# Finer embedding pipeline (four units per tile instead of two halves), regrouped batch order in scratch, and a tower padded to full 128-partition operands

A Trainium2 kernel in raw Bass, reviewed for correctness before it was run.

## The reference

~~~python
import numpy as np
import jax
import jax.numpy as jnp
def _softmax(x, axis=-1):
    return jax.nn.softmax(x, axis=axis)
def _gelu(x):
    return jax.nn.gelu(x, approximate=True)
def _silu(x):
    return jax.nn.silu(x)
def _sigmoid(x):
    return jax.nn.sigmoid(x)
def _layernorm(x, axis=-1, eps=1e-05):
    m = jnp.mean(x, axis=axis, keepdims=True)
    v = jnp.var(x, axis=axis, keepdims=True)
    return (x - m) / jnp.sqrt(v + eps)
def _scatter_add(tgt, idx, src, axis=0):
    return tgt.at[idx].add(src)
def _segment_sum(src, seg, n):
    return jax.ops.segment_sum(src, seg, n)
kernel_name = 'mk_dlrm_tower_d1_rec_r8_a10dfa'
def setup_inputs(seed: int=0):
    np.random.seed(seed)
    _w = jnp.asarray
    def _rec_inputs():
        import jax
        import jax.numpy as jnp
        _tk = jax.random.key(seed)
        dense_ctx = jax.random.normal(jax.random.fold_in(_tk, 190), (1024, 16), jnp.float32)
        ids = jnp.stack([jax.random.randint(jax.random.fold_in(_tk, 200 + f), (1024,), 0, v, jnp.int32) for f, v in enumerate([12500, 125000, 125000, 12500, 1250, 125000, 1250, 1000, 1000, 12500, 1000, 1000, 12500, 1250, 1000, 1250, 1000, 125000, 1250, 1250, 125000, 1000, 125000, 1250, 1000, 12500, 1000, 1250, 1250, 1250, 1250, 125000])], axis=1)
        tbl_0 = 0.05 * jax.random.normal(jax.random.fold_in(_tk, 500 + 0), (12500, 32), jnp.float32)
        tbl_1 = 0.05 * jax.random.normal(jax.random.fold_in(_tk, 500 + 1), (125000, 32), jnp.float32)
        tbl_2 = 0.05 * jax.random.normal(jax.random.fold_in(_tk, 500 + 2), (125000, 32), jnp.float32)
        tbl_3 = 0.05 * jax.random.normal(jax.random.fold_in(_tk, 500 + 3), (12500, 32), jnp.float32)
        tbl_4 = 0.05 * jax.random.normal(jax.random.fold_in(_tk, 500 + 4), (1250, 32), jnp.float32)
        tbl_5 = 0.05 * jax.random.normal(jax.random.fold_in(_tk, 500 + 5), (125000, 32), jnp.float32)
        tbl_6 = 0.05 * jax.random.normal(jax.random.fold_in(_tk, 500 + 6), (1250, 32), jnp.float32)
        tbl_7 = 0.05 * jax.random.normal(jax.random.fold_in(_tk, 500 + 7), (1000, 32), jnp.float32)
        tbl_8 = 0.05 * jax.random.normal(jax.random.fold_in(_tk, 500 + 8), (1000, 32), jnp.float32)
        tbl_9 = 0.05 * jax.random.normal(jax.random.fold_in(_tk, 500 + 9), (12500, 32), jnp.float32)
        tbl_10 = 0.05 * jax.random.normal(jax.random.fold_in(_tk, 500 + 10), (1000, 32), jnp.float32)
        tbl_11 = 0.05 * jax.random.normal(jax.random.fold_in(_tk, 500 + 11), (1000, 32), jnp.float32)
        tbl_12 = 0.05 * jax.random.normal(jax.random.fold_in(_tk, 500 + 12), (12500, 32), jnp.float32)
        tbl_13 = 0.05 * jax.random.normal(jax.random.fold_in(_tk, 500 + 13), (1250, 32), jnp.float32)
        tbl_14 = 0.05 * jax.random.normal(jax.random.fold_in(_tk, 500 + 14), (1000, 32), jnp.float32)
        tbl_15 = 0.05 * jax.random.normal(jax.random.fold_in(_tk, 500 + 15), (1250, 32), jnp.float32)
        tbl_16 = 0.05 * jax.random.normal(jax.random.fold_in(_tk, 500 + 16), (1000, 32), jnp.float32)
        tbl_17 = 0.05 * jax.random.normal(jax.random.fold_in(_tk, 500 + 17), (125000, 32), jnp.float32)
        tbl_18 = 0.05 * jax.random.normal(jax.random.fold_in(_tk, 500 + 18), (1250, 32), jnp.float32)
        tbl_19 = 0.05 * jax.random.normal(jax.random.fold_in(_tk, 500 + 19), (1250, 32), jnp.float32)
        tbl_20 = 0.05 * jax.random.normal(jax.random.fold_in(_tk, 500 + 20), (125000, 32), jnp.float32)
        tbl_21 = 0.05 * jax.random.normal(jax.random.fold_in(_tk, 500 + 21), (1000, 32), jnp.float32)
        tbl_22 = 0.05 * jax.random.normal(jax.random.fold_in(_tk, 500 + 22), (125000, 32), jnp.float32)
        tbl_23 = 0.05 * jax.random.normal(jax.random.fold_in(_tk, 500 + 23), (1250, 32), jnp.float32)
        tbl_24 = 0.05 * jax.random.normal(jax.random.fold_in(_tk, 500 + 24), (1000, 32), jnp.float32)
        tbl_25 = 0.05 * jax.random.normal(jax.random.fold_in(_tk, 500 + 25), (12500, 32), jnp.float32)
        tbl_26 = 0.05 * jax.random.normal(jax.random.fold_in(_tk, 500 + 26), (1000, 32), jnp.float32)
        tbl_27 = 0.05 * jax.random.normal(jax.random.fold_in(_tk, 500 + 27), (1250, 32), jnp.float32)
        tbl_28 = 0.05 * jax.random.normal(jax.random.fold_in(_tk, 500 + 28), (1250, 32), jnp.float32)
        tbl_29 = 0.05 * jax.random.normal(jax.random.fold_in(_tk, 500 + 29), (1250, 32), jnp.float32)
        tbl_30 = 0.05 * jax.random.normal(jax.random.fold_in(_tk, 500 + 30), (1250, 32), jnp.float32)
        tbl_31 = 0.05 * jax.random.normal(jax.random.fold_in(_tk, 500 + 31), (125000, 32), jnp.float32)
        _rk = jax.random.fold_in(_tk, 7)
        W_top1 = 0.0606339 * jax.random.normal(jax.random.fold_in(_tk, 801), (272, 512), jnp.float32)
        W_top2 = 0.0441942 * jax.random.normal(jax.random.fold_in(_tk, 802), (512, 256), jnp.float32)
        W_top3 = 0.0625 * jax.random.normal(jax.random.fold_in(_tk, 803), (256, 1), jnp.float32)
        b_top1 = jnp.zeros((512,), jnp.float32)
        b_top2 = jnp.zeros((256,), jnp.float32)
        return (dense_ctx, ids, tbl_0, tbl_1, tbl_2, tbl_3, tbl_4, tbl_5, tbl_6, tbl_7, tbl_8, tbl_9, tbl_10, tbl_11, tbl_12, tbl_13, tbl_14, tbl_15, tbl_16, tbl_17, tbl_18, tbl_19, tbl_20, tbl_21, tbl_22, tbl_23, tbl_24, tbl_25, tbl_26, tbl_27, tbl_28, tbl_29, tbl_30, tbl_31, W_top1, b_top1, W_top2, b_top2, W_top3)
    dense_ctx, ids, tbl_0, tbl_1, tbl_2, tbl_3, tbl_4, tbl_5, tbl_6, tbl_7, tbl_8, tbl_9, tbl_10, tbl_11, tbl_12, tbl_13, tbl_14, tbl_15, tbl_16, tbl_17, tbl_18, tbl_19, tbl_20, tbl_21, tbl_22, tbl_23, tbl_24, tbl_25, tbl_26, tbl_27, tbl_28, tbl_29, tbl_30, tbl_31, W_top1, b_top1, W_top2, b_top2, W_top3 = _rec_inputs()
    def _L0_rec_setup():
        import jax, jax.numpy as jnp
        import numpy as np
        B, N, K = (256, 32, 32)
        CIN_SIZE = [128, 128]
        key = jax.random.key(seed)
        k1, k2, k3 = jax.random.split(key, 3)
        inputs = jax.random.normal(k1, (B, N, K), dtype=jnp.float32)
        W0 = jax.random.normal(k2, (N * N, CIN_SIZE[0]), dtype=jnp.float32) * 0.04
        W1 = jax.random.normal(k3, (N * CIN_SIZE[0], CIN_SIZE[1]), dtype=jnp.float32) * 0.02
        return {'inputs': inputs, 'W0': W0, 'W1': W1}
    _L0_rec_all = _L0_rec_setup()
    _L0_rec_in = {k: v for k, v in _L0_rec_all.items() if k in ('W0', 'W1')}
    del _L0_rec_all
    return {'dense_ctx': dense_ctx, 'ids': ids, 'tbl_0': tbl_0, 'tbl_1': tbl_1, 'tbl_2': tbl_2, 'tbl_3': tbl_3, 'tbl_4': tbl_4, 'tbl_5': tbl_5, 'tbl_6': tbl_6, 'tbl_7': tbl_7, 'tbl_8': tbl_8, 'tbl_9': tbl_9, 'tbl_10': tbl_10, 'tbl_11': tbl_11, 'tbl_12': tbl_12, 'tbl_13': tbl_13, 'tbl_14': tbl_14, 'tbl_15': tbl_15, 'tbl_16': tbl_16, 'tbl_17': tbl_17, 'tbl_18': tbl_18, 'tbl_19': tbl_19, 'tbl_20': tbl_20, 'tbl_21': tbl_21, 'tbl_22': tbl_22, 'tbl_23': tbl_23, 'tbl_24': tbl_24, 'tbl_25': tbl_25, 'tbl_26': tbl_26, 'tbl_27': tbl_27, 'tbl_28': tbl_28, 'tbl_29': tbl_29, 'tbl_30': tbl_30, 'tbl_31': tbl_31, 'W_top1': W_top1, 'b_top1': b_top1, 'W_top2': W_top2, 'b_top2': b_top2, 'W_top3': W_top3, 'L0_rec_W0': _L0_rec_in['W0'], 'L0_rec_W1': _L0_rec_in['W1']}
def reference(dense_ctx, ids, tbl_0, tbl_1, tbl_2, tbl_3, tbl_4, tbl_5, tbl_6, tbl_7, tbl_8, tbl_9, tbl_10, tbl_11, tbl_12, tbl_13, tbl_14, tbl_15, tbl_16, tbl_17, tbl_18, tbl_19, tbl_20, tbl_21, tbl_22, tbl_23, tbl_24, tbl_25, tbl_26, tbl_27, tbl_28, tbl_29, tbl_30, tbl_31, W_top1, b_top1, W_top2, b_top2, W_top3, L0_rec_W0, L0_rec_W1):
    import jax
    import jax.numpy as jnp
    def _L0_rec_ref(inputs, W0, W1):
        import jax, jax.numpy as jnp
        import numpy as np
        B, N, K = (256, 32, 32)
        CIN_SIZE = [128, 128]
        b, n, k = inputs.shape
        x = inputs
        res = []
        for W in (W0, W1):
            prev = x.shape[1]
            z = jnp.einsum('bhd,bmd->bhmd', inputs, x).reshape(b, n * prev, k)
            x = jnp.einsum('bpd,pj->bjd', z, W)
            res.append(x)
        out = jnp.sum(jnp.concatenate(res, axis=1), axis=-1)
        return out
    e = jnp.stack([tbl_0[ids[:, 0]], tbl_1[ids[:, 1]], tbl_2[ids[:, 2]], tbl_3[ids[:, 3]], tbl_4[ids[:, 4]], tbl_5[ids[:, 5]], tbl_6[ids[:, 6]], tbl_7[ids[:, 7]], tbl_8[ids[:, 8]], tbl_9[ids[:, 9]], tbl_10[ids[:, 10]], tbl_11[ids[:, 11]], tbl_12[ids[:, 12]], tbl_13[ids[:, 13]], tbl_14[ids[:, 14]], tbl_15[ids[:, 15]], tbl_16[ids[:, 16]], tbl_17[ids[:, 17]], tbl_18[ids[:, 18]], tbl_19[ids[:, 19]], tbl_20[ids[:, 20]], tbl_21[ids[:, 21]], tbl_22[ids[:, 22]], tbl_23[ids[:, 23]], tbl_24[ids[:, 24]], tbl_25[ids[:, 25]], tbl_26[ids[:, 26]], tbl_27[ids[:, 27]], tbl_28[ids[:, 28]], tbl_29[ids[:, 29]], tbl_30[ids[:, 30]], tbl_31[ids[:, 31]]], axis=1)
    z = _L0_rec_ref(e, L0_rec_W0, L0_rec_W1)
    z = z.reshape(z.shape[0], -1)
    h = jnp.concatenate([z, dense_ctx], axis=1)
    h = jnp.maximum(h @ W_top1 + b_top1, 0.0)
    h = jnp.maximum(h @ W_top2 + b_top2, 0.0)
    y = h @ W_top3
    return y
_drawn_inputs = setup_inputs
def setup_inputs(seed=0):
    import zlib
    import numpy as np
    out = dict(_drawn_inputs(seed))
    spreads = {'b_top1': (0.0, 0.1), 'b_top2': (0.0, 0.1)}
    factors = {'tbl_0': 4.61,
     'tbl_1': 4.969,
     'tbl_2': 4.815,
     'tbl_3': 5.208,
     'tbl_4': 4.885,
     'tbl_5': 4.97,
     'tbl_6': 4.971,
     'tbl_7': 5.186,
     'tbl_8': 5.024,
     'tbl_9': 4.932,
     'tbl_10': 4.631,
     'tbl_11': 5.052,
     'tbl_12': 5.215,
     'tbl_13': 4.79,
     'tbl_14': 4.898,
     'tbl_15': 4.766,
     'tbl_16': 5.259,
     'tbl_17': 5.055,
     'tbl_18': 5.463,
     'tbl_19': 5.092,
     'tbl_20': 4.78,
     'tbl_21': 4.988,
     'tbl_22': 5.023,
     'tbl_23': 5.026,
     'tbl_24': 5.037,
     'tbl_25': 4.935,
     'tbl_26': 4.587,
     'tbl_27': 5.153,
     'tbl_28': 5.121,
     'tbl_29': 5.042,
     'tbl_30': 4.735,
     'tbl_31': 4.638,
     'L0_rec_W1': 8.0}
    for name, (base, spread) in spreads.items():
        noise = np.random.default_rng([zlib.crc32(name.encode()), seed]).standard_normal(out[name].shape)
        drawn = base * np.exp(spread * noise) if base else spread * noise
        out[name] = jnp.asarray(drawn.astype(out[name].dtype))
    for name, factor in factors.items():
        out[name] = (out[name] * factor).astype(out[name].dtype)
    return out
~~~

## The kernel before

This version passed the check below.

~~~python
import concourse.bass as bass
from concourse import mybir
from contextlib import ExitStack
import itertools
F32 = mybir.dt.float32
F32R = mybir.dt.float32r
I32 = mybir.dt.int32
ALU = mybir.AluOpType
ACT = mybir.ActivationFunctionType
AX = mybir.AxisListType
P = 128
N_FIELDS = 32
DIM = 32
SHIFTS = 4
NQ = 4
DUPS = 16
ROWS = N_FIELDS + DUPS
def factors(h, s, t):
    a, b = t // 2, t % 2
    return (h + 4 - 4 * a) % N_FIELDS, (h + 4 + s + 8 * b) % N_FIELDS
def dlrm_cin_tower(nc, dense_t, ids, bases, table, w_top1, vec_in, w_top2, w0_pairs, w0_rest, w1, scratch, out):
    F, D, J = N_FIELDS, DIM, P
    B = out.shape[0]
    ND, H1, H2 = dense_t.shape[0], w_top1.shape[1], w_top2.shape[1]
    TILES = B // P
    BANK = 512
    CHUNKS = P * D // BANK
    TOTAL = TILES * CHUNKS
    PAIRS = TOTAL // 2
    COLS = P * D
    BC = BANK // D
    GU = BC // NQ
    KT1 = 2
    N1, N2 = H1 // P, H2 // P
    WHOLE = 2
    SPLIT = SHIFTS - WHOLE
    RING = 5
    ZB = 3
    RUN = COLS // NQ
    HALVES = 2
    HG = P // NQ // HALVES
    EARLY = 1
    RING16 = 4
    GROUP = 4
    LEAD = 6
    ctx = ExitStack()
    with ctx:
        def sb(name, shape, dt=F32):
            return ctx.enter_context(nc.sbuf_tensor(name, shape, dt))
        def ps(name, shape):
            return ctx.enter_context(nc.psum_tensor(name, shape, F32))
        def sem(name):
            return ctx.enter_context(nc.semaphore(name))
        ident = sb("ident", [P, P])
        idc = sb("idc", [P, TILES, P // NQ], I32)
        base = sb("base", [P, 1], I32)
        rows = sb("rows", [P, TILES, P // NQ], I32)
        w0f = sb("w0f", [P, SHIFTS, J])
        w0h = sb("w0h", [P, SPLIT, J], F32R)
        w0l = sb("w0l", [P, SPLIT, J], F32R)
        w16m = sb("w16m", [3 * F, 2, J], F32R)
        w1s = sb("w1s", [P, F, J])
        wt1 = sb("wt1", [P, KT1, H1])
        wt1d = sb("wt1d", [ND, H1])
        wt2 = sb("wt2", [P, N1, H2])
        dT = sb("dT", [ND, B])
        vec = sb("vec", [P, N1 + 2 * N2])
        emb = [sb(f"emb{i}", [P, P // NQ, D]) for i in range(2)]
        eblk = sb("eblk", [P, P // NQ, NQ, F])
        fac = [sb(f"fac{i}", [P, SHIFTS, BANK]) for i in range(RING)]
        b16 = [sb(f"b16{i}", [F, 2, BANK]) for i in range(RING16)]
        z = [sb(f"z{i}", [P, WHOLE, BANK]) for i in range(ZB)]
        zh = [sb(f"zh{i}", [P, SPLIT, BANK], F32R) for i in range(2)]
        zl = [sb(f"zl{i}", [P, SPLIT, BANK], F32R) for i in range(2)]
        z16 = sb("z16", [F, BANK])
        z16p = [sb(f"z16p{i}", [3 * F, BANK], F32R) for i in range(2)]
        x1 = [sb(f"x1{i}", [P, BC, D]) for i in range(3)]
        x1t = [sb(f"x1t{i}", [P, GU, P]) for i in range(2)]
        G = sb("G", [P, F, P])
        zf = sb("zf", [P, KT1, B])
        h1 = sb("h1", [P, N1, P])
        h2 = sb("h2", [P, N2, P])
        y = [sb(f"y{i}", [1, P]) for i in range(2)]
        XO = [ps(f"XO{i}", [P, BANK]) for i in range(2)]
        U0 = ps("U0", [P, BANK])
        U1 = ps("U1", [P, BANK])
        ZS = ps("ZS", [P, SPLIT, BANK])
        WA = ps("WA", [P, BANK])
        M = ps("M", [P, N1, P])
        const_s = sem("const_s")
        table_loaded = sem("table_loaded")
        ids_loaded = sem("ids_loaded")
        w0_loaded = sem("w0_loaded")
        w1_loaded = sem("w1_loaded")
        tower_loaded = sem("tower_loaded")
        prep = sem("prep")
        eblk_zero = sem("eblk_zero")
        rows_made = sem("rows_made")
        gathered = [[sem(f"gathered{i}{j}") for j in range(HALVES)] for i in range(2)]
        stored = [sem(f"stored{j}") for j in range(HALVES)]
        et_made = sem("et_made")
        eblk_made = sem("eblk_made")
        loaded = [sem(f"loaded{i}") for i in range(RING)]
        loaded16 = [sem(f"loaded16{i}") for i in range(RING16)]
        z_done = sem("z_done")
        zs_done = sem("zs_done")
        z16_done = sem("z16_done")
        zh_done = sem("zh_done")
        zl_done = sem("zl_done")
        z16h_done = sem("z16h_done")
        z16l_done = sem("z16l_done")
        x1_made = sem("x1_made")
        x1_kept = sem("x1_kept")
        xt_made = sem("xt_made")
        xt_kept = sem("xt_kept")
        g_made = sem("g_made")
        g_kept = sem("g_kept")
        summed = sem("summed")
        x2_made = sem("x2_made")
        x2_kept = sem("x2_kept")
        l1_made = sem("l1_made")
        l1_kept = sem("l1_kept")
        l2_made = sem("l2_made")
        l2_kept = sem("l2_kept")
        y_made = sem("y_made")
        y_kept = sem("y_kept")
        y_stored = [sem(f"y_stored{i}") for i in range(2)]
        def wait(eng, s, value):
            if value > 0:
                eng.wait_ge(s, value)
        LOADS = 16 * SHIFTS
        STORES = 16 * 2
        X2_AT, L1_AT, L2_AT, Y_AT = 10, 11, 13, 14
        LAST = CHUNKS * (TILES - 1) + Y_AT + 1
        def place(n, start=0):
            half, s = divmod(n, NQ)
            at = start + P // NQ * s + BC * half
            return slice(at, at + BC)
        def tile_at(i, lag):
            k, n = divmod(i - lag, CHUNKS)
            return k if n == 0 and 0 <= k < TILES else None
        block = ctx.enter_context(nc.Block())
        @block.sync
        def _(eng):
            eng.dma_start(idc[:, :, :], ids).then_inc(ids_loaded, 16)
            eng.dma_start(base[:, :], bases).then_inc(ids_loaded, 16)
            eng.dma_start(z[0][:, 0, :].rearrange("p (t j) -> p t j", j=J), w0_pairs[0]).then_inc(w0_loaded, 16)
            eng.dma_start(z[1][:, 0, :].rearrange("p (t j) -> p t j", j=J), w0_pairs[1]).then_inc(w0_loaded, 16)
            eng.dma_start(z[0][0:F, 1, 0:2 * J].rearrange("p (x j) -> p x j", j=J), w0_rest[0]).then_inc(w0_loaded, 16)
            eng.dma_start(z[1][0:F, 1, 0:2 * J].rearrange("p (x j) -> p x j", j=J), w0_rest[1]).then_inc(w0_loaded, 16)
            eng.dma_start(w1s[:, :, :], w1.rearrange("(h m) j -> m h j", m=P)).then_inc(w1_loaded, 16)
            eng.dma_start(wt1[:, :, :], w_top1[0:KT1 * P, :].rearrange("(t p) n -> p t n", p=P)).then_inc(tower_loaded, 16)
            eng.dma_start(wt1d[:, :], w_top1[KT1 * P:KT1 * P + ND, :]).then_inc(tower_loaded, 16)
            eng.dma_start(wt2[:, :, :], w_top2.rearrange("(t p) n -> p t n", p=P)).then_inc(tower_loaded, 16)
            eng.dma_start(vec[:, :], vec_in).then_inc(tower_loaded, 16)
            eng.dma_start(dT[:, :], dense_t).then_inc(tower_loaded, 16)
            def store(k, half):
                par = k % 2
                eng.wait_ge(gathered[par][half], 16 * HG * (k // 2 + 1))
                for row, n in ((0, P), (F, NQ * DUPS)):
                    dst = bass.AP(scratch.tensor, scratch.offset + (k * ROWS + row) * COLS + BANK * half,
                                  [[RUN, n], [1, BANK]])
                    eng.dma_start(dst, emb[par][0:n, HG * half:HG * half + HG, :].rearrange("p g d -> p (g d)"))\
                       .then_inc(stored[half], 16)
            def load(k, n):
                i = CHUNKS * k + n
                half, s = divmod(n, NQ)
                at = scratch.offset + k * ROWS * COLS + RUN * s + BANK * half
                if s == 0:
                    eng.wait_ge(stored[half], STORES * (k + 1))
                wait(eng, zs_done, i - RING + 1)
                for a in range(2):
                    eng.dma_start(fac[i % RING][:, a, :],
                                  bass.AP(scratch.tensor, at + (4 - 4 * a) * COLS, [[COLS, F], [0, 4], [1, BANK]]))\
                       .then_inc(loaded[i % RING], 16)
                for b in range(2):
                    eng.dma_start(fac[i % RING][:, 2 + b, :],
                                  bass.AP(scratch.tensor, at + (4 + 8 * b) * COLS, [[COLS, F], [COLS, 4], [1, BANK]]))\
                       .then_inc(loaded[i % RING], 16)
                if n % 2 == 0:
                    p = i // 2
                    wait(eng, z16_done, p - RING16 + 1)
                    for side in range(2):
                        eng.dma_start(b16[p % RING16][:, side, :],
                                      bass.AP(scratch.tensor, at + side * (F // 2) * COLS,
                                              [[COLS, F // 2], [RUN, 2], [1, BANK]])).then_inc(loaded16[p % RING16], 16)
            def result(k):
                eng.wait_ge(y_kept, k + 1)
                eng.dma_start(out[P * k:P * k + P, :].rearrange("b o -> o b"), y[k % 2][:, :]).then_inc(y_stored[k % 2], 16)
            store(0, 0)
            for i in range(TOTAL):
                k, n = divmod(i, CHUNKS)
                load(k, n)
                if i + EARLY < TOTAL and (i + EARLY) % NQ == 0:
                    j = (i + EARLY) // NQ
                    store(j // HALVES, j % HALVES)
                if n == 0 and k > 2:
                    result(k - 3)
            result(TILES - 3)
            result(TILES - 2)
            result(TILES - 1)
            for par in range(2):
                eng.wait_ge(y_stored[par], 16 * (TILES // 2))
        @block.gpsimd
        def _(eng):
            eng.memset(ident[:, :], 0.0).then_inc(const_s, 1)
            eng.wait_ge(const_s, 1)
            eng.affine_select(out=ident[:, :], in_=ident[:, :], compare_op=ALU.not_equal, fill=1.0,
                              base=0, pattern=[[-1, P]], channel_multiplier=1).then_inc(const_s, 1)
            eng.wait_ge(rows_made, 1)
            for k in range(TILES):
                par = k % 2
                for half in range(HALVES):
                    if k > 1:
                        eng.wait_ge(stored[half], STORES * (k - 1))
                        eng.wait_ge(et_made, HALVES * (k - 2) + half + 1)
                    for g in range(HG * half, HG * half + HG):
                        if g % GROUP == 0:
                            wait(eng, zs_done, CHUNKS * (k - 1) + g // GROUP - LEAD)
                        eng.indirect_dma_start(emb[par][:, g, :], None, table,
                                               bass.IndirectOffsetOnAxis(rows[:, k, g:g + 1], 0))\
                           .then_inc(gathered[par][half], 16)
        @block.scalar
        def _(eng):
            def copy(dst, src):
                return eng.activation(dst, src, ACT.Copy)
            def z_high(i):
                eng.wait_ge(zs_done, i + 1)
                wait(eng, x1_made, i - 1)
                copy(zh[i % 2][:, :, :], ZS[:, :, :]).then_inc(zh_done, 1)
            def z16_high(p):
                eng.wait_ge(z16_done, p + 1)
                wait(eng, x1_made, 2 * p - 2)
                for q in range(2):
                    copy(z16p[p % 2][F * q:F * q + F, :], z16[:, :]).then_inc(z16h_done, 1)
            def x1_copy(i):
                eng.wait_ge(x1_made, i + 1)
                wait(eng, xt_made, i - 2)
                wait(eng, summed, i - 2)
                copy(x1[i % 3][:, :, :], XO[i % 2][:, :].rearrange("p (b d) -> p b d", d=D)).then_inc(x1_kept, 1)
            def xt_copy(i):
                eng.wait_ge(xt_made, i + 1)
                wait(eng, g_made, i - 1)
                copy(x1t[i % 2][:, :, :], U0[:, :].rearrange("p (u m) -> p u m", m=P)).then_inc(xt_kept, 1)
            def eblk_copy(k, half, part):
                if part == 0:
                    eng.wait_ge(et_made, HALVES * k + half + 1)
                    wait(eng, g_made, CHUNKS * (k - 1) + NQ * half + NQ)
                for v in (2 * part, 2 * part + 1):
                    r = slice(F * v, F * v + F)
                    copy(eblk[r, 16 * half:16 * half + 16, v, :].rearrange("p (g s) h -> p g s h", s=NQ),
                         WA[r, :].rearrange("p (g h s) -> p g s h", g=NQ, s=NQ)).then_inc(eblk_made, 1)
            def g_copy(i):
                k, n = divmod(i, CHUNKS)
                eng.wait_ge(g_made, i + 1)
                if n == 0:
                    wait(eng, x2_made, k)
                copy(G[:, :, place(n)], U1[:, :].rearrange("p (b h) -> p h b", h=F)).then_inc(g_kept, 1)
            def x2_copy(k):
                eng.wait_ge(x2_made, k + 1)
                copy(zf[:, 1, P * k:P * k + P], WA[:, 0:P]).then_inc(x2_kept, 1)
            def hidden1(k):
                eng.wait_ge(l1_made, k + 1)
                wait(eng, l2_made, k)
                for a in range(N1):
                    eng.activation(h1[:, a, :], M[:, a, :], ACT.Relu, bias=vec[:, a:a + 1]).then_inc(l1_kept, 1)
            def hidden2(k):
                eng.wait_ge(l2_made, k + 1)
                wait(eng, y_made, k)
                for a in range(N2):
                    eng.activation(h2[:, a, :], M[:, a, :], ACT.Relu, bias=vec[:, N1 + a:N1 + a + 1]).then_inc(l2_kept, 1)
            def y_copy(k):
                eng.wait_ge(y_made, k + 1)
                wait(eng, y_stored[k % 2], 16 * (k // 2))
                copy(y[k % 2][:, :], M[0:1, 0, :]).then_inc(y_kept, 1)
            eng.wait_ge(const_s, 2)
            copy(h2[:, 0, 0:1], ident[:, 0:1]).then_inc(table_loaded, 1)
            eng.wait_ge(table_loaded, 1)
            eng.wait_ge(tower_loaded, 16 * 5)
            eng.wait_ge(eblk_zero, 1)
            for i in range(-1, LAST + 1):
                if 0 <= i - 1 < TOTAL:
                    x1_copy(i - 1)
                if 0 <= i - 2 < TOTAL:
                    xt_copy(i - 2)
                if 0 <= i - 3 < TOTAL:
                    g_copy(i - 3)
                if 0 <= i + 1 < TOTAL:
                    z_high(i + 1)
                    if (i + 1) % 2 == 0:
                        z16_high((i + 1) // 2)
                for part in range(2):
                    j = i - part
                    if 0 <= j < TOTAL and j % NQ == 0:
                        eblk_copy(*divmod(j // NQ, HALVES), part)
                if tile_at(i, X2_AT + 1) is not None:
                    x2_copy(tile_at(i, X2_AT + 1))
                if tile_at(i, L1_AT + 1) is not None:
                    hidden1(tile_at(i, L1_AT + 1))
                if tile_at(i, L2_AT + 1) is not None:
                    hidden2(tile_at(i, L2_AT + 1))
                if tile_at(i, Y_AT + 1) is not None:
                    y_copy(tile_at(i, Y_AT + 1))
        @block.vector
        def _(eng):
            eng.wait_ge(ids_loaded, 16 * 2)
            ids_flat = idc[:, :, :].rearrange("p k g -> p (k g)")
            every = bass.AP(base[:, :].tensor, base[:, :].offset, [list(base[:, :].ap[0]), [0, TILES * P // NQ]])
            eng.tensor_tensor(rows[:, :, :].rearrange("p k g -> p (k g)"), ids_flat, every, ALU.add).then_inc(rows_made, 1)
            eng.memset(eblk[:, :, :, :], 0.0).then_inc(eblk_zero, 1)
            eng.wait_ge(w0_loaded, 16 * 4)
            rest, other = (z[q][0:F, 1, 0:2 * J].rearrange("p (x j) -> p x j", j=J) for q in range(2))
            eng.tensor_tensor(w0f[:, :, :].rearrange("p t j -> p (t j)"), z[0][:, 0, :], z[1][:, 0, :], ALU.add).then_inc(prep, 1)
            eng.tensor_tensor(rest, rest, other, ALU.add).then_inc(prep, 1)
            eng.wait_ge(prep, 2)
            eng.tensor_copy(w0h[:, :, :], w0f[:, WHOLE:, :]).then_inc(prep, 1)
            eng.tensor_copy(w16m[0:F, :, :], rest).then_inc(prep, 1)
            eng.tensor_copy(w16m[2 * F:3 * F, :, :], rest).then_inc(prep, 1)
            eng.wait_ge(prep, 5)
            eng.tensor_tensor(w0l[:, :, :], w0f[:, WHOLE:, :], w0h[:, :, :].bitcast(F32), ALU.subtract).then_inc(prep, 1)
            eng.tensor_tensor(w16m[F:2 * F, :, :], rest, w16m[0:F, :, :].bitcast(F32), ALU.subtract).then_inc(prep, 1)
            eng.wait_ge(prep, 7)
            def products(i):
                s = i % RING
                eng.wait_ge(loaded[s], LOADS * (i // RING + 1))
                wait(eng, x1_made, i - ZB + 1)
                f = fac[s][:, :, :]
                equal = bass.AP(f.tensor, f.offset, [list(f.ap[0]), [0, 2], [1, BANK]])
                eng.tensor_tensor(z[i % ZB][:, :, :], equal, fac[s][:, 2:4, :], ALU.mult).then_inc(z_done, 1)
            def products_split(i):
                s = i % RING
                f = fac[s][:, :, :]
                wait(eng, zl_done, i)
                equal = bass.AP(f.tensor, f.offset + BANK, [list(f.ap[0]), [0, 2], [1, BANK]])
                eng.tensor_tensor(ZS[:, :, :], equal, fac[s][:, 2:4, :], ALU.mult).then_inc(zs_done, 1)
            def products16(p):
                eng.wait_ge(loaded16[p % RING16], 16 * 2 * (p // RING16 + 1))
                wait(eng, z16h_done, 2 * p)
                wait(eng, z16l_done, p)
                eng.tensor_tensor(z16[:, :], b16[p % RING16][:, 0, :], b16[p % RING16][:, 1, :], ALU.mult).then_inc(z16_done, 1)
            def z_low(i):
                eng.wait_ge(zh_done, i + 1)
                wait(eng, x1_made, i - 1)
                eng.tensor_tensor(zl[i % 2][:, :, :], ZS[:, :, :], zh[i % 2][:, :, :].bitcast(F32), ALU.subtract)\
                   .then_inc(zl_done, 1)
            def z16_low(p):
                eng.wait_ge(z16h_done, 2 * p + 2)
                zp = z16p[p % 2]
                eng.tensor_tensor(zp[2 * F:3 * F, :], z16[:, :], zp[0:F, :].bitcast(F32), ALU.subtract).then_inc(z16l_done, 1)
            def sum_d(i):
                eng.wait_ge(x1_kept, i + 1)
                k, n = divmod(i, CHUNKS)
                eng.tensor_reduce(zf[:, 0, place(n, P * k)], x1[i % 3][:, :, :], AX.X, ALU.add).then_inc(summed, 1)
            for i in range(-2, TOTAL + 2):
                if i + 2 < TOTAL:
                    products(i + 2)
                if 0 <= i + 1 < TOTAL:
                    z_low(i + 1)
                    if (i + 1) % 2 == 0:
                        z16_low((i + 1) // 2)
                if i + 2 < TOTAL:
                    products_split(i + 2)
                    if (i + 2) % 2 == 0:
                        products16((i + 2) // 2)
                if i - 2 >= 0:
                    sum_d(i - 2)
        @block.tensor
        def _(eng):
            def products(i):
                zb, b, o = z[i % ZB], i % 2, XO[i % 2][:, :]
                wait(eng, x1_kept, i - 1)
                eng.wait_ge(z_done, i + 1)
                for t in range(WHOLE):
                    eng.matmul(o, w0f[:, t, :], zb[:, t, :], start=(t == 0), stop=False)
                eng.wait_ge(zh_done, i + 1)
                for t in range(SPLIT):
                    eng.matmul(o, w0h[:, t, :], zh[b][:, t, :], start=(WHOLE == 0 and t == 0), stop=False)
                    eng.matmul(o, w0l[:, t, :], zh[b][:, t, :], start=False, stop=False)
                eng.wait_ge(zl_done, i + 1)
                for t in range(SPLIT):
                    eng.matmul(o, w0h[:, t, :], zl[b][:, t, :], start=False, stop=False)
                eng.wait_ge(z16l_done, i // 2 + 1)
                eng.matmul(o, w16m[:, i % 2, :], z16p[i // 2 % 2][:, :], start=False, stop=True).then_inc(x1_made, 1)
            def transposes(i):
                eng.wait_ge(x1_kept, i + 1)
                wait(eng, xt_kept, i)
                flat = x1[i % 3][:, :, :].rearrange("p b d -> p (b d)")
                for u in range(GU):
                    t = eng.transpose(U0[:, P * u:P * u + P], flat[:, P * u:P * u + P], ident[:, :])
                t.then_inc(xt_made, 1)
            def emb_transposes(k, half):
                eng.wait_ge(gathered[k % 2][half], 16 * HG * (k // 2 + 1))
                wait(eng, eblk_made, NQ * (HALVES * k + half))
                wait(eng, x2_kept, k if half else k - 1)
                for q in range(NQ):
                    g = HG * half + NQ * q
                    t = eng.transpose(WA[:, P * q:P * q + P], emb[k % 2][:, g:g + NQ, :].rearrange("p g d -> p (g d)"), ident[:, :])
                t.then_inc(et_made, 1)
            def g_products(i):
                k, n = divmod(i, CHUNKS)
                half, s = divmod(n, NQ)
                eng.wait_ge(xt_kept, i + 1)
                wait(eng, g_kept, i)
                if s == 0:
                    eng.wait_ge(eblk_made, NQ * (HALVES * k + half + 1))
                for u in range(GU):
                    m = eng.matmul(U1[:, P * u:P * u + P], x1t[i % 2][:, u, :],
                                   eblk[:, 16 * half + NQ * u + s, :, :].rearrange("p v h -> p (v h)"), start=True, stop=True)
                m.then_inc(g_made, 1)
            def x2_products(k):
                eng.wait_ge(g_kept, CHUNKS * (k + 1))
                wait(eng, x2_kept, k)
                wait(eng, eblk_made, min(NQ * (HALVES * (k + 1) + 1), NQ * HALVES * TILES))
                for h in range(F):
                    m = eng.matmul(WA[:, 0:P], w1s[:, h, :], G[:, h, :], start=(h == 0), stop=(h == F - 1))
                m.then_inc(x2_made, 1)
            def hidden1(k):
                rows = slice(P * k, P * k + P)
                eng.wait_ge(x2_kept, k + 1)
                eng.wait_ge(summed, CHUNKS * (k + 1))
                wait(eng, y_kept, k)
                for a in range(N1):
                    cols = slice(P * a, P * a + P)
                    for c in range(KT1):
                        eng.matmul(M[:, a, :], wt1[:, c, cols], zf[:, c, rows], start=(c == 0), stop=False)
                    m = eng.matmul(M[:, a, :], wt1d[:, cols], dT[:, rows], start=False, stop=True)
                m.then_inc(l1_made, 1)
            def hidden2(k):
                eng.wait_ge(l1_kept, N1 * (k + 1))
                for a in range(N2):
                    cols = slice(P * a, P * a + P)
                    for c in range(N1):
                        m = eng.matmul(M[:, a, :], wt2[:, c, cols], h1[:, c, :], start=(c == 0), stop=(c == N1 - 1))
                m.then_inc(l2_made, 1)
            def result(k):
                eng.wait_ge(l2_kept, N2 * (k + 1))
                for a in range(N2):
                    w = N1 + N2 + a
                    m = eng.matmul(M[0:1, 0, :], vec[:, w:w + 1], h2[:, a, :], start=(a == 0), stop=(a == N2 - 1))
                m.then_inc(y_made, 1)
            eng.wait_ge(const_s, 2)
            eng.wait_ge(prep, 7)
            eng.wait_ge(w1_loaded, 16)
            eng.wait_ge(tower_loaded, 16 * 5)
            for i in range(LAST):
                if i < TOTAL:
                    products(i)
                if i < TOTAL and i % NQ == 0:
                    emb_transposes(*divmod(i // NQ, HALVES))
                if 0 <= i - 1 < TOTAL:
                    transposes(i - 1)
                if 0 <= i - 2 < TOTAL:
                    g_products(i - 2)
                if tile_at(i, X2_AT) is not None:
                    x2_products(tile_at(i, X2_AT))
                if tile_at(i, L1_AT) is not None:
                    hidden1(tile_at(i, L1_AT))
                if tile_at(i, L2_AT) is not None:
                    hidden2(tile_at(i, L2_AT))
                if tile_at(i, Y_AT) is not None:
                    result(tile_at(i, Y_AT))
def kernel(**inputs):
    import numpy as np
    import concourse.bacc as bacc
    from concourse.bass_utils import run_bass_kernel_spmd
    F, D = N_FIELDS, DIM
    ids = np.asarray(inputs["ids"])
    batch = ids.shape[0]
    w0 = np.asarray(inputs["L0_rec_W0"])
    n_out = w0.shape[1]
    first = np.zeros((2, P, SHIFTS, n_out), w0.dtype)
    for h in range(F):
        for s in range(4):
            for t in range(SHIFTS):
                a, b = factors(h, s, t)
                first[0, 4 * h + s, t] = w0[F * a + b]
                if a != b:
                    first[1, 4 * h + s, t] = w0[F * b + a]
    rest = np.zeros((2, F, 2, n_out), w0.dtype)
    for h in range(F // 2):
        for x in range(2):
            rest[0, 2 * h + x, x] = w0[F * h + h + F // 2]
            rest[1, 2 * h + x, x] = w0[F * (h + F // 2) + h]
    tiles = ids.reshape(batch // P, NQ, P // NQ, F).transpose(3, 1, 0, 2).reshape(P, batch // P, P // NQ)
    tables = [np.asarray(inputs[f"tbl_{f}"]) for f in range(F)]
    starts = [0] + list(itertools.accumulate(len(t) for t in tables))[:F - 1]
    bases = np.repeat(np.array(starts, ids.dtype), NQ).reshape(P, 1)
    vec = np.concatenate([np.asarray(inputs[n]).reshape(-1, P) for n in ("b_top1", "b_top2", "W_top3")]).T
    laid = {"dense_t": np.asarray(inputs["dense_ctx"]).T, "ids": tiles, "W_top1": inputs["W_top1"], "vec": vec,
            "W_top2": inputs["W_top2"], "W0_pairs": first, "W0_rest": rest, "W1": inputs["L0_rec_W1"],
            "bases": bases, "table": np.concatenate(tables)}
    nc = bacc.Bacc("TRN2", target_bir_lowering=False, num_devices=1)
    arrays, aps = {}, {}
    for name, value in laid.items():
        a = np.ascontiguousarray(value)
        arrays[f"in_{name}"] = a
        aps[name] = nc.dram_tensor(f"in_{name}", a.shape, mybir.dt.from_np(a.dtype), kind="ExternalInput").ap()
    scratch = nc.dram_tensor("scratch", (batch // P, ROWS, P * D), F32).ap()
    out = nc.dram_tensor("out_y", (batch, 1), F32, kind="ExternalOutput").ap()
    dlrm_cin_tower(nc, aps["dense_t"], aps["ids"], aps["bases"], aps["table"], aps["W_top1"], aps["vec"],
                   aps["W_top2"], aps["W0_pairs"], aps["W0_rest"], aps["W1"], scratch, out)
    r = run_bass_kernel_spmd(nc, [arrays], core_ids=[0])
    return r.results[0]["out_y"]
~~~

## The change

The embedding path of each 128-row tile is cut into four units of eight gathers instead of two halves of sixteen, so that stores, loads, transposes and block-diagonal copies start sooner and in smaller pieces. Scratch is laid out so that one unit is 1024 contiguous columns and every 512-column chunk holds two batch quarters of eight rows each; `chunk_at` maps a chunk back to its batch columns. The small tower operands `wt1d`, `dT` and a new `wt3` are zero-padded so that the tower's matmuls work on full 128-partition operands.

~~~diff
--- before.py
+++ after.py
@@ -29,17 +29,19 @@
     PAIRS = TOTAL // 2
     COLS = P * D
     BC = BANK // D
     GU = BC // NQ
+    UNITS = 4
+    PER = CHUNKS // UNITS
+    UG = P // NQ // UNITS
+    WIDTH = UG // NQ
+    URUN = UG * D
     KT1 = 2
     N1, N2 = H1 // P, H2 // P
     WHOLE = 2
     SPLIT = SHIFTS - WHOLE
     RING = 5
     ZB = 3
-    RUN = COLS // NQ
-    HALVES = 2
-    HG = P // NQ // HALVES
     EARLY = 1
     RING16 = 4
     GROUP = 4
     LEAD = 6
@@ -60,12 +62,13 @@
         w0l = sb("w0l", [P, SPLIT, J], F32R)
         w16m = sb("w16m", [3 * F, 2, J], F32R)
         w1s = sb("w1s", [P, F, J])
         wt1 = sb("wt1", [P, KT1, H1])
-        wt1d = sb("wt1d", [ND, H1])
+        wt1d = sb("wt1d", [P, H1])
         wt2 = sb("wt2", [P, N1, H2])
-        dT = sb("dT", [ND, B])
+        dT = sb("dT", [P, B])
         vec = sb("vec", [P, N1 + 2 * N2])
+        wt3 = sb("wt3", [P, N2, P])
         emb = [sb(f"emb{i}", [P, P // NQ, D]) for i in range(2)]
         eblk = sb("eblk", [P, P // NQ, NQ, F])
         fac = [sb(f"fac{i}", [P, SHIFTS, BANK]) for i in range(RING)]
         b16 = [sb(f"b16{i}", [F, 2, BANK]) for i in range(RING16)]
@@ -94,11 +97,13 @@
         w1_loaded = sem("w1_loaded")
         tower_loaded = sem("tower_loaded")
         prep = sem("prep")
         eblk_zero = sem("eblk_zero")
+        tower_zero = sem("tower_zero")
+        wt3_made = sem("wt3_made")
         rows_made = sem("rows_made")
-        gathered = [[sem(f"gathered{i}{j}") for j in range(HALVES)] for i in range(2)]
-        stored = [sem(f"stored{j}") for j in range(HALVES)]
+        gathered = [[sem(f"gathered{i}{j}") for j in range(UNITS)] for i in range(2)]
+        stored = [sem(f"stored{j}") for j in range(UNITS)]
         et_made = sem("et_made")
         eblk_made = sem("eblk_made")
         loaded = [sem(f"loaded{i}") for i in range(RING)]
         loaded16 = [sem(f"loaded16{i}") for i in range(RING16)]
@@ -131,12 +136,11 @@
         LOADS = 16 * SHIFTS
         STORES = 16 * 2
         X2_AT, L1_AT, L2_AT, Y_AT = 10, 11, 13, 14
         LAST = CHUNKS * (TILES - 1) + Y_AT + 1
-        def place(n, start=0):
-            half, s = divmod(n, NQ)
-            at = start + P // NQ * s + BC * half
-            return slice(at, at + BC)
+        def chunk_at(n):
+            unit, x = divmod(n, PER)
+            return slice(PER * x, PER * x + PER), slice(UG * unit, UG * unit + UG)
         def tile_at(i, lag):
             k, n = divmod(i - lag, CHUNKS)
             return k if n == 0 and 0 <= k < TILES else None
         block = ctx.enter_context(nc.Block())
@@ -149,26 +153,26 @@
             eng.dma_start(z[0][0:F, 1, 0:2 * J].rearrange("p (x j) -> p x j", j=J), w0_rest[0]).then_inc(w0_loaded, 16)
             eng.dma_start(z[1][0:F, 1, 0:2 * J].rearrange("p (x j) -> p x j", j=J), w0_rest[1]).then_inc(w0_loaded, 16)
             eng.dma_start(w1s[:, :, :], w1.rearrange("(h m) j -> m h j", m=P)).then_inc(w1_loaded, 16)
             eng.dma_start(wt1[:, :, :], w_top1[0:KT1 * P, :].rearrange("(t p) n -> p t n", p=P)).then_inc(tower_loaded, 16)
-            eng.dma_start(wt1d[:, :], w_top1[KT1 * P:KT1 * P + ND, :]).then_inc(tower_loaded, 16)
             eng.dma_start(wt2[:, :, :], w_top2.rearrange("(t p) n -> p t n", p=P)).then_inc(tower_loaded, 16)
             eng.dma_start(vec[:, :], vec_in).then_inc(tower_loaded, 16)
-            eng.dma_start(dT[:, :], dense_t).then_inc(tower_loaded, 16)
-            def store(k, half):
+            eng.wait_ge(tower_zero, 3)
+            eng.dma_start(wt1d[0:ND, :], w_top1[KT1 * P:KT1 * P + ND, :]).then_inc(tower_loaded, 16)
+            eng.dma_start(dT[0:ND, :], dense_t).then_inc(tower_loaded, 16)
+            def store(k, unit):
                 par = k % 2
-                eng.wait_ge(gathered[par][half], 16 * HG * (k // 2 + 1))
-                for row, n in ((0, P), (F, NQ * DUPS)):
-                    dst = bass.AP(scratch.tensor, scratch.offset + (k * ROWS + row) * COLS + BANK * half,
-                                  [[RUN, n], [1, BANK]])
-                    eng.dma_start(dst, emb[par][0:n, HG * half:HG * half + HG, :].rearrange("p g d -> p (g d)"))\
-                       .then_inc(stored[half], 16)
+                eng.wait_ge(gathered[par][unit], 16 * UG * (k // 2 + 1))
+                for row, n in ((0, F), (F, DUPS)):
+                    dst = bass.AP(scratch.tensor, scratch.offset + (k * ROWS + row) * COLS + NQ * URUN * unit,
+                                  [[COLS, n], [URUN, NQ], [1, URUN]])
+                    eng.dma_start(dst, emb[par][0:NQ * n, UG * unit:UG * unit + UG, :].rearrange("p g d -> p (g d)"))\
+                       .then_inc(stored[unit], 16)
             def load(k, n):
                 i = CHUNKS * k + n
-                half, s = divmod(n, NQ)
-                at = scratch.offset + k * ROWS * COLS + RUN * s + BANK * half
-                if s == 0:
-                    eng.wait_ge(stored[half], STORES * (k + 1))
+                at = scratch.offset + k * ROWS * COLS + BANK * n
+                if n % PER == 0:
+                    eng.wait_ge(stored[n // PER], STORES * (k + 1))
                 wait(eng, zs_done, i - RING + 1)
                 for a in range(2):
                     eng.dma_start(fac[i % RING][:, a, :],
                                   bass.AP(scratch.tensor, at + (4 - 4 * a) * COLS, [[COLS, F], [0, 4], [1, BANK]]))\
@@ -182,19 +186,18 @@
                     wait(eng, z16_done, p - RING16 + 1)
                     for side in range(2):
                         eng.dma_start(b16[p % RING16][:, side, :],
                                       bass.AP(scratch.tensor, at + side * (F // 2) * COLS,
-                                              [[COLS, F // 2], [RUN, 2], [1, BANK]])).then_inc(loaded16[p % RING16], 16)
+                                              [[COLS, F // 2], [BANK, 2], [1, BANK]])).then_inc(loaded16[p % RING16], 16)
             def result(k):
                 eng.wait_ge(y_kept, k + 1)
                 eng.dma_start(out[P * k:P * k + P, :].rearrange("b o -> o b"), y[k % 2][:, :]).then_inc(y_stored[k % 2], 16)
             store(0, 0)
             for i in range(TOTAL):
                 k, n = divmod(i, CHUNKS)
                 load(k, n)
-                if i + EARLY < TOTAL and (i + EARLY) % NQ == 0:
-                    j = (i + EARLY) // NQ
-                    store(j // HALVES, j % HALVES)
+                if i + EARLY < TOTAL and (i + EARLY) % PER == 0:
+                    store(*divmod((i + EARLY) // PER, UNITS))
                 if n == 0 and k > 2:
                     result(k - 3)
             result(TILES - 3)
             result(TILES - 2)
@@ -209,18 +212,18 @@
                               base=0, pattern=[[-1, P]], channel_multiplier=1).then_inc(const_s, 1)
             eng.wait_ge(rows_made, 1)
             for k in range(TILES):
                 par = k % 2
-                for half in range(HALVES):
+                for unit in range(UNITS):
                     if k > 1:
-                        eng.wait_ge(stored[half], STORES * (k - 1))
-                        eng.wait_ge(et_made, HALVES * (k - 2) + half + 1)
-                    for g in range(HG * half, HG * half + HG):
+                        eng.wait_ge(stored[unit], STORES * (k - 1))
+                        eng.wait_ge(et_made, UNITS * (k - 2) + unit + 1)
+                    for g in range(UG * unit, UG * unit + UG):
                         if g % GROUP == 0:
                             wait(eng, zs_done, CHUNKS * (k - 1) + g // GROUP - LEAD)
                         eng.indirect_dma_start(emb[par][:, g, :], None, table,
                                                bass.IndirectOffsetOnAxis(rows[:, k, g:g + 1], 0))\
-                           .then_inc(gathered[par][half], 16)
+                           .then_inc(gathered[par][unit], 16)
         @block.scalar
         def _(eng):
             def copy(dst, src):
                 return eng.activation(dst, src, ACT.Copy)
@@ -241,22 +244,24 @@
             def xt_copy(i):
                 eng.wait_ge(xt_made, i + 1)
                 wait(eng, g_made, i - 1)
                 copy(x1t[i % 2][:, :, :], U0[:, :].rearrange("p (u m) -> p u m", m=P)).then_inc(xt_kept, 1)
-            def eblk_copy(k, half, part):
-                if part == 0:
-                    eng.wait_ge(et_made, HALVES * k + half + 1)
-                    wait(eng, g_made, CHUNKS * (k - 1) + NQ * half + NQ)
-                for v in (2 * part, 2 * part + 1):
+            def eblk_copy(k, unit):
+                eng.wait_ge(et_made, UNITS * k + unit + 1)
+                wait(eng, g_made, CHUNKS * (k - 1) + PER * (unit + 1))
+                many = WIDTH * NQ
+                for v in range(NQ):
                     r = slice(F * v, F * v + F)
-                    copy(eblk[r, 16 * half:16 * half + 16, v, :].rearrange("p (g s) h -> p g s h", s=NQ),
-                         WA[r, :].rearrange("p (g h s) -> p g s h", g=NQ, s=NQ)).then_inc(eblk_made, 1)
+                    copy(eblk[r, many * unit:many * unit + many, v, :].rearrange("p (g s) h -> p g s h", s=NQ),
+                         WA[r, 0:WIDTH * P].rearrange("p (g h s) -> p g s h", g=WIDTH, s=NQ)).then_inc(eblk_made, 1)
             def g_copy(i):
                 k, n = divmod(i, CHUNKS)
                 eng.wait_ge(g_made, i + 1)
                 if n == 0:
                     wait(eng, x2_made, k)
-                copy(G[:, :, place(n)], U1[:, :].rearrange("p (b h) -> p h b", h=F)).then_inc(g_kept, 1)
+                s, g = chunk_at(n)
+                copy(G[:, :, :].rearrange("p h (s b) -> p h s b", s=NQ)[:, :, s, g],
+                     U1[:, :].rearrange("p (s b h) -> p h s b", s=PER, h=F)).then_inc(g_kept, 1)
             def x2_copy(k):
                 eng.wait_ge(x2_made, k + 1)
                 copy(zf[:, 1, P * k:P * k + P], WA[:, 0:P]).then_inc(x2_kept, 1)
             def hidden1(k):
@@ -276,8 +281,9 @@
             eng.wait_ge(const_s, 2)
             copy(h2[:, 0, 0:1], ident[:, 0:1]).then_inc(table_loaded, 1)
             eng.wait_ge(table_loaded, 1)
             eng.wait_ge(tower_loaded, 16 * 5)
+            copy(wt3[:, :, 0], vec[:, N1 + N2:]).then_inc(wt3_made, 1)
             eng.wait_ge(eblk_zero, 1)
             for i in range(-1, LAST + 1):
                 if 0 <= i - 1 < TOTAL:
                     x1_copy(i - 1)
@@ -288,14 +294,12 @@
                 if 0 <= i + 1 < TOTAL:
                     z_high(i + 1)
                     if (i + 1) % 2 == 0:
                         z16_high((i + 1) // 2)
-                for part in range(2):
-                    j = i - part
-                    if 0 <= j < TOTAL and j % NQ == 0:
-                        eblk_copy(*divmod(j // NQ, HALVES), part)
                 if tile_at(i, X2_AT + 1) is not None:
                     x2_copy(tile_at(i, X2_AT + 1))
+                if 0 <= i - 1 < TOTAL and (i - 1) % PER == 0:
+                    eblk_copy(*divmod((i - 1) // PER, UNITS))
                 if tile_at(i, L1_AT + 1) is not None:
                     hidden1(tile_at(i, L1_AT + 1))
                 if tile_at(i, L2_AT + 1) is not None:
                     hidden2(tile_at(i, L2_AT + 1))
@@ -306,8 +310,10 @@
             eng.wait_ge(ids_loaded, 16 * 2)
             ids_flat = idc[:, :, :].rearrange("p k g -> p (k g)")
             every = bass.AP(base[:, :].tensor, base[:, :].offset, [list(base[:, :].ap[0]), [0, TILES * P // NQ]])
             eng.tensor_tensor(rows[:, :, :].rearrange("p k g -> p (k g)"), ids_flat, every, ALU.add).then_inc(rows_made, 1)
+            for part in (wt1d[:, :], dT[:, :], wt3[:, :, :]):
+                eng.memset(part, 0.0).then_inc(tower_zero, 1)
             eng.memset(eblk[:, :, :, :], 0.0).then_inc(eblk_zero, 1)
             eng.wait_ge(w0_loaded, 16 * 4)
             rest, other = (z[q][0:F, 1, 0:2 * J].rearrange("p (x j) -> p x j", j=J) for q in range(2))
             eng.tensor_tensor(w0f[:, :, :].rearrange("p t j -> p (t j)"), z[0][:, 0, :], z[1][:, 0, :], ALU.add).then_inc(prep, 1)
@@ -349,9 +355,11 @@
                 eng.tensor_tensor(zp[2 * F:3 * F, :], z16[:, :], zp[0:F, :].bitcast(F32), ALU.subtract).then_inc(z16l_done, 1)
             def sum_d(i):
                 eng.wait_ge(x1_kept, i + 1)
                 k, n = divmod(i, CHUNKS)
-                eng.tensor_reduce(zf[:, 0, place(n, P * k)], x1[i % 3][:, :, :], AX.X, ALU.add).then_inc(summed, 1)
+                s, g = chunk_at(n)
+                eng.tensor_reduce(zf[:, 0, P * k:P * k + P].rearrange("p (s b) -> p s b", s=NQ)[:, s, g],
+                                  x1[i % 3][:, :, :].rearrange("p (s b) d -> p s b d", s=PER), AX.X, ALU.add).then_inc(summed, 1)
             for i in range(-2, TOTAL + 2):
                 if i + 2 < TOTAL:
                     products(i + 2)
                 if 0 <= i + 1 < TOTAL:
@@ -387,31 +395,33 @@
                 flat = x1[i % 3][:, :, :].rearrange("p b d -> p (b d)")
                 for u in range(GU):
                     t = eng.transpose(U0[:, P * u:P * u + P], flat[:, P * u:P * u + P], ident[:, :])
                 t.then_inc(xt_made, 1)
-            def emb_transposes(k, half):
-                eng.wait_ge(gathered[k % 2][half], 16 * HG * (k // 2 + 1))
-                wait(eng, eblk_made, NQ * (HALVES * k + half))
-                wait(eng, x2_kept, k if half else k - 1)
-                for q in range(NQ):
-                    g = HG * half + NQ * q
+            def emb_transposes(k, unit):
+                eng.wait_ge(gathered[k % 2][unit], 16 * UG * (k // 2 + 1))
+                wait(eng, eblk_made, NQ * (UNITS * k + unit))
+                wait(eng, x2_kept, k if unit else k - 1)
+                for q in range(WIDTH):
+                    g = UG * unit + NQ * q
                     t = eng.transpose(WA[:, P * q:P * q + P], emb[k % 2][:, g:g + NQ, :].rearrange("p g d -> p (g d)"), ident[:, :])
                 t.then_inc(et_made, 1)
             def g_products(i):
                 k, n = divmod(i, CHUNKS)
-                half, s = divmod(n, NQ)
+                unit, x = divmod(n, PER)
                 eng.wait_ge(xt_kept, i + 1)
                 wait(eng, g_kept, i)
-                if s == 0:
-                    eng.wait_ge(eblk_made, NQ * (HALVES * k + half + 1))
+                if x == 0:
+                    eng.wait_ge(eblk_made, NQ * (UNITS * k + unit + 1))
                 for u in range(GU):
+                    s, g = divmod(u, WIDTH)
+                    at = NQ * (WIDTH * unit + g) + PER * x + s
                     m = eng.matmul(U1[:, P * u:P * u + P], x1t[i % 2][:, u, :],
-                                   eblk[:, 16 * half + NQ * u + s, :, :].rearrange("p v h -> p (v h)"), start=True, stop=True)
+                                   eblk[:, at, :, :].rearrange("p v h -> p (v h)"), start=True, stop=True)
                 m.then_inc(g_made, 1)
             def x2_products(k):
                 eng.wait_ge(g_kept, CHUNKS * (k + 1))
                 wait(eng, x2_kept, k)
-                wait(eng, eblk_made, min(NQ * (HALVES * (k + 1) + 1), NQ * HALVES * TILES))
+                wait(eng, eblk_made, min(NQ * (UNITS * (k + 1) + 1), NQ * UNITS * TILES))
                 for h in range(F):
                     m = eng.matmul(WA[:, 0:P], w1s[:, h, :], G[:, h, :], start=(h == 0), stop=(h == F - 1))
                 m.then_inc(x2_made, 1)
             def hidden1(k):
@@ -433,21 +443,21 @@
                         m = eng.matmul(M[:, a, :], wt2[:, c, cols], h1[:, c, :], start=(c == 0), stop=(c == N1 - 1))
                 m.then_inc(l2_made, 1)
             def result(k):
                 eng.wait_ge(l2_kept, N2 * (k + 1))
+                eng.wait_ge(wt3_made, 1)
                 for a in range(N2):
-                    w = N1 + N2 + a
-                    m = eng.matmul(M[0:1, 0, :], vec[:, w:w + 1], h2[:, a, :], start=(a == 0), stop=(a == N2 - 1))
+                    m = eng.matmul(M[:, 0, :], wt3[:, a, :], h2[:, a, :], start=(a == 0), stop=(a == N2 - 1))
                 m.then_inc(y_made, 1)
             eng.wait_ge(const_s, 2)
             eng.wait_ge(prep, 7)
             eng.wait_ge(w1_loaded, 16)
             eng.wait_ge(tower_loaded, 16 * 5)
             for i in range(LAST):
                 if i < TOTAL:
                     products(i)
-                if i < TOTAL and i % NQ == 0:
-                    emb_transposes(*divmod(i // NQ, HALVES))
+                if 0 <= i - 1 < TOTAL and (i - 1) % PER == 0:
+                    emb_transposes(*divmod((i - 1) // PER, UNITS))
                 if 0 <= i - 1 < TOTAL:
                     transposes(i - 1)
                 if 0 <= i - 2 < TOTAL:
                     g_products(i - 2)
~~~

## The check

The check is the build for the chip, then a run in the instruction-level simulator with its race detector on. The run must end, and the outputs must be finite and agree with the reference within bounds. The ways it can end:

A. it passes
B. a data race: two accesses to the same memory (SBUF, PSUM or DRAM) that nothing orders, a PSUM bank conflict among them
C. a semaphore race: a wait that different increments can meet, or an increment or clear that is not ordered with a wait and can change what the wait sees
D. deadlock or hang: instructions wait on each other for ever, whether the build finds the cycle, the simulator stops, or the run times out
E. NaN or inf turns up in an output or on the way
F. wrong values: finite, but they differ from the reference by more than the check allows
G. a read of memory that was never written or still holds another tile's data, or an access out of bounds
H. the build refuses the kernel: no space, an operand or instruction that the hardware rules do not allow, or a check of the builder such as low-precision accumulation
I. the chip stops the program with an error

## The review, before the run

The constants are TILES=8, CHUNKS=8, TOTAL=64, UNITS=4, PER=2, UG=8, WIDTH=2 and URUN=256.

**Layout.**
- `store` sends partition 4f+q, columns 8u..8u+7, to scratch column 1024u+256q+32g'+d. Chunk n=2u+x therefore holds q in {2x, 2x+1} and g' in 0..7, which is what `chunk_at` returns.
- In x1, group u covers s=u//2 and g=u%2, matching `divmod(u, WIDTH)`.
- `eblk_copy` puts quarter q of group g at 8·unit+4g+q. `g_products` reads `NQ * (WIDTH * unit + g) + PER * x + s`, the same slot.
- U1's columns are (s, b, h), as `g_copy` unpacks them. G and zf are indexed by 32q+g, the output row order.
- The b16 load takes chunks n and n+1 for even n. Both lie in one unit, so the one `stored` wait covers them. The largest scratch row read is 12+31+3=46, below 48.

**Counts.**
- `gathered[par][unit]` rises by 128 per use and is awaited at `16 * UG * (k // 2 + 1)`.
- `stored[unit]` rises by 32 per tile. `store(k+1, u)` is issued after the load that waits for tile k, so no later increment can stand in for a missing one.
- `tower_loaded` still gets five DMAs, 80 in all. `eblk_made` reaches 4·4·8=128, which is the `min` cap in `x2_products`.
- The last `store` is issued at i=61, and the last transposes and eblk copy run at i=63, so all 32 units are served.

**WA bank.**
- Tensor issues emb(k+1,0) at 8k+9, x2(k) at 8k+10 and emb(k+1,1) at 8k+11.
- x2(k) waits for the eblk copies of (k+1,0). emb(k+1,1) waits for `x2_kept` ≥ k+1, and each later unit waits for the previous unit's `eblk_made`. The PE write and ScalarE read are ordered every time.

**Deadlock.**
- emb(k+1,1) needs `x2_copy(k)` in Scalar's iteration 8k+11. That copy now stands before `eblk_copy`, which itself needs emb(k+1,1); the old order would have locked.
- Scalar's earlier work in that iteration needs only Tensor iteration 8k+10 and Vector steps already enabled.
- `g_products(8k+2u)` at iteration 8k+2u+2 needs the eblk copy from Scalar iteration 8k+2u+1, which is reachable.
- Sync blocks in `store` at i=8k+2u-1. The gathers it needs wait for `zs_done` ≥ 8k+2u-13 and for transposes two tiles back.
- Sync's new `eng.wait_ge(tower_zero, 3)` follows the ids DMAs, and Vector's memsets need only those.

**Reuse.** The eblk overwrite waits for `g_made` ≥ 8(k-1)+2(u+1), the last reader of exactly those slots. emb reuse waits for `stored` and `et_made` per unit. G reuse waits for `x2_made`. Stores of unit u+1 and loads of unit u touch disjoint scratch columns.

**Tower padding.**
- The memsets of wt1d, dT and wt3 finish before `tower_zero` reaches 3, and Sync then issues the two 16-row DMAs.
- Scalar writes wt3 before waiting on `eblk_zero`. Its order after the wt3 memset runs through Sync's wait, those DMAs and `tower_loaded` = 80, since 80 needs both. Tensor waits for the same 80 and for `wt3_made`.
- `result` writes all of `M[:, 0, :]`, row 0 is the answer, and `hidden1` waits for `y_kept`. Zero padding leaves the sums unchanged, and no NaN fill remains.

**Space and shapes.**
- SBUF comes to about 190.5 KiB per partition, under the roughly 208 KiB that the Trainium skill's page "SBUF — State Buffer" gives as usable. PSUM stays at eight banks.
- `g_copy` now has three free dimensions on both sides, as the eblk copy's input already had. `tensor_reduce` maps [P,2,8,32] to [P,2,8].
- The store pairs a [32,4,256] DRAM pattern with a [128,256] SBUF slice. The fac loads already pair unequal shapes with equal element counts.

**Least trust.** The store and b16 patterns come first: their inner DRAM dimensions are now contiguous and could merge, so the builder must balance them against shorter SBUF rows. The DMA-carried ordering of the wt3 memset comes second. Neither yields a fault on reading.

Chances: A 89%, B 3%, C 1%, D 2%, E 0.5%, F 1.5%, G 0.5%, H 2%, I 0.5%.

Forecast: A.

## The result

The version passed the check.

## An earlier try

An earlier version of this change deadlocked:

~~~text
DeadlockException: Deadlock detected!
simulate(): machine quiescent with 9 timeline(s) still parked — deadlock:
  core 0 I-1674: parked on SemWait { wait: SyncWait { sync_type: semaphore, id: 123, ant_name: Some("et_made"), wait_mode: sem_ge_imm, wait_value: Some(6), wait_reg: None }, receive_overhead_ns: 4 }
  core 0 I-222: parked on SemWait { wait: SyncWait { sync_type: semaphore, id: 135, ant_name: Some("zs_done"), wait_mode: sem_ge_imm, wait_value: Some(15), wait_reg: None }, receive_overhead_ns: 0 }
  core 0 I-2880: parked on SemWait { wait: SyncWait { sync_type: semaphore, id: 137, ant_name: Some("zh_done"), wait_mode: sem_ge_imm, wait_value: Some(14), wait_reg: None }, receive_overhead_ns: 11 }
  core 0 I-3882: parked on DeviceAcquire { device: Engine { engine: PE, component: WAIT_STAGE }, role: OTHER, parts: DeviceParts { mask: 65535, mode: 0 } }
  core 0 I-3882: parked on SemWait { wait: SyncWait { sync_type: semaphore, id: 149, ant_name: Some("x2_kept"), wait_mode: sem_ge_imm, wait_value: Some(1), wait_reg: None }, receive_overhead_ns: 29 }
[cut]
~~~

From that version to this one:

~~~diff
--- before.py
+++ after.py
@@ -295,10 +295,10 @@
                     z_high(i + 1)
                     if (i + 1) % 2 == 0:
                         z16_high((i + 1) // 2)
+                if tile_at(i, X2_AT + 1) is not None:
+                    x2_copy(tile_at(i, X2_AT + 1))
                 if 0 <= i - 1 < TOTAL and (i - 1) % PER == 0:
                     eblk_copy(*divmod((i - 1) // PER, UNITS))
-                if tile_at(i, X2_AT + 1) is not None:
-                    x2_copy(tile_at(i, X2_AT + 1))
                 if tile_at(i, L1_AT + 1) is not None:
                     hidden1(tile_at(i, L1_AT + 1))
                 if tile_at(i, L2_AT + 1) is not None:
~~~

## Why

**The order of Scalar's two WA copies is the place that an earlier try decides.** WA holds two things: the embedding transposes of tile k+1 and the layer-2 sums of tile k. Four steps matter for k=0.

- Tensor trip 10 runs `x2_products(0)` into WA.
- Tensor trip 11 runs `emb_transposes(1, 1)`, since (11-1)//2 = 5 and `divmod(5, 4)` is (1, 1). Before its transposes it does `wait(eng, x2_kept, k if unit else k - 1)`, so it needs `x2_kept` ≥ 1. Only after its transposes does it raise `et_made` to 6.
- Scalar trip 11 owns `x2_copy(0)`, which raises `x2_kept` to 1, because `tile_at(11, X2_AT + 1)` is 0.
- Scalar trip 11 also owns `eblk_copy(1, 1)`, which waits for `et_made` ≥ 4·1+1+1 = 6.

In the earlier try `eblk_copy(1, 1)` stood before `x2_copy(0)`. Scalar waited on Tensor for `et_made` 6, and Tensor waited on Scalar for `x2_kept` 1.

The tool text shows both values, `et_made` 6 and `x2_kept` 1. Value 6 also fits GpSimd's gathers for k=3, unit 1, which would only be a follower. Either way `et_made` is below 6, so Tensor has not finished `emb_transposes(1, 1)`, and no earlier Tensor step waits for `x2_kept` 1.

Two other parked waits fit as followers.
- `zh_done` 14 is Vector's `z_low(13)`, one Scalar trip ahead.
- `zs_done` 15 is Sync's load 19, since 19-5+1 = 15.

The printed difference is only the exchange of these two calls, and this version passed. `x2_copy(k)` no longer stands behind `eblk_copy`; its own wait is for `x2_made`, which Tensor raises one trip before it needs the copy.

In the kernel before, the second half's transposes came at Tensor trip 8k+12 and its copy, in two parts, at Scalar trips 8k+12 and 8k+13. `x2_copy(k)` at 8k+11 was already past, so the order inside one trip did not matter.

**WA reuse.** The `x2_kept` wait keeps unit 1 of the next tile off WA until the sums are copied. `wait(eng, eblk_made, NQ * (UNITS * k + unit))` keeps each unit off it until the previous unit's four copies are done. Dropping the `x2_kept` wait would leave a Tensor write and a Scalar read of one bank unordered (not run). The `eblk_made` value is also awaited by `g_products` one Tensor trip earlier, so by this reading that order would hold without the second wait (not run).

**Batch order.** `store` puts quarter q of a unit at column 256q inside 1024 columns. Chunk n therefore holds quarters 2x and 2x+1, which is what `chunk_at` returns to `g_copy` and `sum_d`. `g_products` reads slot `NQ * (WIDTH * unit + g) + PER * x + s`, where `eblk_copy` put it. Keeping the old `place` would have paired sums with wrong batch rows and given wrong finite values (not run).

**Padding.** `wt1d` and `dT` have data in partitions 0–15 only. The three memsets raise `tower_zero` to 3, and `eng.wait_ge(tower_zero, 3)` holds the two loads behind them. Tensor then waits for `tower_loaded` 80, which those loads complete. The same chain orders Scalar's write of `wt3` column 0 after its memset. Without the memsets the matmuls would read never-written bytes, which the simulator fills with NaN (not run).

**Counts.** Eight gathers give 128 per unit, matching `16 * UG * (k // 2 + 1)`. `eblk_made` ends at 4·4·8 = 128, the cap in `x2_products`.

**Not settled.** No run leaves out a single wait, so the runs do not show which of the other waits are needed. Nothing shown measures speed.

## On a chip

No run on a chip is shown, so its timing and its float32r rounding in the split products stay open. The skill page "PSUM — Partial Sum Buffer" says that two engines on one bank and quadrant at the same time raise an error there, and the reading of the code above finds WA's users ordered.

## The review in hindsight

The forecast was right, and the deciding step is in its deadlock section: "That copy now stands before `eblk_copy`, which itself needs emb(k+1,1); the old order would have locked." The earlier try confirms this. It had the two calls in the other order and stopped with waits on `et_made` 6 and `x2_kept` 1. The review reached this by placing the transposes of the next tile's unit 1 and `x2_copy(k)` in the same trip, 8k+11, and asking which Scalar call comes first.

Its count of the tower padding, through Sync's wait and `tower_loaded` = 80, also agrees with the pass under the race detector. The store pattern and the DMA-carried order of the `wt3` memset, named as least trusted, gave no fault.

The exchange of two Scalar calls was the line that separated a pass from a deadlock. The review had settled that line by reading, so its list of least trust rightly names other places. Its phrase "the old order" leaves out that the order was harmless in the kernel before, where the two copies fell in different trips.

## What to carry to other kernels

When a pipeline is cut into finer steps, recompute in which trip each wait and each increment now falls. Two calls that used to lie in different trips can land in the same one, and then their order inside an in-order engine can decide between a pass and a deadlock. For a buffer that two pipelines share, write down the trip of each user on both engines, and put the copy that frees the buffer before any wait on work that needs it free.
